# A change to a kernel

A Trainium2 kernel in raw Bass. Each change is traced through the code before it is run; then its result is given, and at the end why.

## The inputs

From the reference program:

~~~python
kernel_name = 'mk_lm_tower_d2_tok_ids1024_r4_16020e'
~~~

The reference program's inputs, by name, type and shape:

~~~text
x: int32 [16, 256]
L0_tok_W_E: float32 [50257, 256]
L0_attn_ln1_g: float32 [256]
L0_attn_ln1_b: float32 [256]
L0_attn_ln2_g: float32 [256]
L0_attn_ln2_b: float32 [256]
L0_attn_Wr: float32 [256, 256]
L0_attn_Ww: float32 [256, 256]
L0_attn_Wk: float32 [256, 256]
L0_attn_Wv: float32 [256, 256]
L0_attn_Wo: float32 [256, 256]
L0_attn_time_decay: float32 [256]
L0_attn_time_first: float32 [256]
L0_attn_Wkey: float32 [1024, 256]
L0_attn_Wval: float32 [256, 1024]
L0_attn_Wrec: float32 [256, 256]
L0_ffn_W1: float32 [8, 256, 1024]
L0_ffn_b1: float32 [8, 1024]
L0_ffn_W2: float32 [8, 1024, 256]
L0_ffn_b2: float32 [8, 256]
L0_ffn_Wr: float32 [256, 8]
L0_ffn_br: float32 [8]
L1_attn_Wk: float32 [256, 256]
L1_attn_Wr: float32 [256, 256]
L1_attn_Wo: float32 [256, 256]
L1_attn_time_decay: float32 [256]
L1_attn_time_first: float32 [256]
L1_ffn_n1_w: float32 [256]
L1_ffn_n2_w: float32 [256]
L1_ffn_wq: float32 [256, 256]
L1_ffn_wk: float32 [256, 256]
L1_ffn_wv: float32 [256, 256]
L1_ffn_wo: float32 [256, 256]
L1_ffn_qn_w: float32 [16]
L1_ffn_kn_w: float32 [16]
L1_ffn_gate_w: float32 [4, 256]
L1_ffn_e0_up: float32 [512, 256]
L1_ffn_e0_down: float32 [256, 512]
L1_ffn_e1_w1: float32 [512, 256]
L1_ffn_e1_w2: float32 [512, 256]
L1_ffn_e1_down: float32 [256, 512]
L1_ffn_e2_l1: float32 [512, 256]
L1_ffn_e2_l2: float32 [512, 512]
L1_ffn_e2_l3: float32 [512, 512]
L1_ffn_e2_l4: float32 [256, 512]
L1_ffn_e3_down: float32 [256, 256]
L1_ffn_e3_up: float32 [512, 256]
L1_ffn_e3_out: float32 [256, 512]
~~~

## The kernel

This version passes the check below. Parts that the changes do not touch are left out, as marked.

~~~python
import concourse.bass as bass
from concourse import mybir
from contextlib import ExitStack
F32 = mybir.dt.float32
BF16 = mybir.dt.bfloat16
I32 = mybir.dt.int32
U32 = mybir.dt.uint32
ALU = mybir.AluOpType
ACT = mybir.ActivationFunctionType
AX = mybir.AxisListType
P = 128
BATCH, SEQ, D = 16, 256, 256
N = BATCH * SEQ
KC = D // P
TT = 512
EPS1 = 1.1920929e-07
TILES = N // TT
# ... lines 18 to 22 left out
F0 = 1024
OFF_A = {}
_at = 0
for _name, _k, _n in (("Ww", D, D), ("Wk", D, D), ("Wv", D, D), ("Wr", D, D), ("Wo", D, D),
                      ("Wrec", D, D), ("Wkey", D, F0), ("Wval", F0, D)):
# ... lines 28 to 33 left out
HEADS, HD = 16, 16
ZERO = 64
DZ = D - ZERO
E1, HID = 4, 512
OFF_C = {}
_at = 0
for _name, _k, _n in (("Wk", D, D), ("Wr", D, D), ("Wo", D, D),
                      ("wqk", D, 2 * D), ("wv", D, D), ("wo", D, DZ),
                      ("e0_up", D, HID), ("e0_down", HID, DZ),
                      ("e1_w1", D, HID), ("e1_w2", D, HID), ("e1_down", HID, DZ),
                      ("e2_l1", D, HID), ("e2_l2", HID, HID), ("e2_l3", HID, HID), ("e2_l4", HID, DZ),
                      ("e3_down", D, D), ("e3_up", D, HID), ("e3_out", HID, DZ)):
# ... lines 46 to 48 left out
PIECES = E0 * TILES
PIECE_E, PIECE_C = COLS_E // TILES, COLS_C // PIECES
# ... lines 51 to 59 left out
class Steps:
    def __init__(self, eng, count):
        self.eng, self.count = eng, count
    def begin(self, t):
        self.t, self.n = t, 0
    def done(self, ins):
        ins.then_inc(self.count.sem, 1)
        self.n += 1
    def settle(self):
        self.eng.wait_ge(self.count.sem, self.count.at(self.t, self.n))
    def end(self):
        assert self.n == self.count.per, (self.n, self.count.per)
class Chip:
    pass
def phase_load(nc, c):
    CH = 1024
    NCH = COLS_A // CH
    with ExitStack() as x:
        stage = x.enter_context(nc.sbuf_tensor("stage_a", [P, NCH, CH], F32))
# ... lines 79 to 87 left out
        def _(sp):
            for dst, src in ((c.tok, c.i["tok"]), (c.vec, c.i["vec"]), (c.b1, c.i["b1"]),
# ... lines 90 to 93 left out
            for k in range(NCH):
                sp.dma_start(stage[:, k, :], c.i["WA"][:, k * CH:(k + 1) * CH]).then_inc(s_w[k], 16)
            sp.wait_ge(s_v, 8 * 16)
        @block.scalar
        def _(act):
            act.wait_ge(s_v, 8 * 16)
            act.activation(c.dec[:, 0:4], c.vec[:, VEC["decay0"]:VEC["decay0"] + 4], ACT.Exp).then_inc(s_d, 1)
            for k in range(NCH):
                act.wait_ge(s_w[k], 16)
                act.activation(c.WA_hi[:, k * CH:(k + 1) * CH], stage[:, k, :], ACT.Copy).then_inc(s_hi, 1)
        @block.vector
        def _(dve):
# ... lines 106 to 116 left out
            for w, rest, parts in zip(c.rw, c.rw_rest, c.rw3):
                dve.tensor_copy(parts[:, 0, :], w[:, :]).then_inc(s_p, 1)
            for n, (w, rest, parts) in enumerate(zip(c.rw, c.rw_rest, c.rw3)):
                dve.wait_ge(s_p, 2)
                dve.tensor_tensor(rest[:, :], w[:, :], parts[:, 0, :], ALU.subtract).then_inc(s_p, 1)
            for n, (w, rest, parts) in enumerate(zip(c.rw, c.rw_rest, c.rw3)):
                dve.wait_ge(s_p, 4)
                dve.tensor_copy(parts[:, 1, :], rest[:, :]).then_inc(s_p, 1)
            for n, (w, rest, parts) in enumerate(zip(c.rw, c.rw_rest, c.rw3)):
                dve.wait_ge(s_p, 6)
                dve.tensor_tensor(parts[:, 2, :], rest[:, :], parts[:, 1, :], ALU.subtract).then_inc(s_p, 1)
            for k in range(NCH):
                dve.wait_ge(s_hi, k + 1)
                dve.tensor_tensor(c.WA_lo[:, k * CH:(k + 1) * CH], stage[:, k, :],
# ... lines 131 to 150 left out
ORDER_A = "ag c0 bx b0 d0 b1 c1 b2 c2 z0 c3 z1 a0 c4 an c5 c6 a1".split()
def phase_a(nc, c):
    KA, KF, KB = 5, 14, 20
    with ExitStack() as x:
        def sb(name, shape, dt=F32):
            return x.enter_context(nc.sbuf_tensor("a_" + name, shape, dt))
        def count(name, per):
            return Count(x.enter_context(nc.semaphore("a_" + name)), per)
        fb = [x.enter_context(nc.psum_tensor(f"a_front{k}", [P, TT], F32)) for k in range(4)]
        bb = [x.enter_context(nc.psum_tensor(f"a_back{k}", [P, TT], F32)) for k in range(4)]
        emb, h0, x1, xn = (sb(n, [P, SUB * D]) for n in ("emb", "h0", "x1", "xn"))
        fst, bst = sb("fst", [P, SUB, 6]), sb("bst", [P, SUB, 6])
        fmv, bmv = sb("fmv", [P, SUB, 2]), sb("bmv", [P, SUB, 2])
        frs, brs = sb("frs", [P, 6, SUB]), sb("brs", [P, 2, SUB])
# ... lines 165 to 176 left out
        f_var, f_rstd = count("f_var", 1), count("f_rstd", 1)
        b_var, b_rstd = count("b_var", 2), count("b_rstd", 2)
        f_pool, b_pool = count("f_pool", 6), count("b_pool", 2)
        xn_ready, xnT = count("xn_ready", 1), count("xnT", KC)
# ... lines 181 to 191 left out
        a_steps, f_steps, b_steps = count("a_steps", KA), count("f_steps", KF), count("b_steps", KB)
        W = {n: (o, w) for n, (o, w) in OFF_A.items()}
        def wslice(part, name, kc, lo, n):
            o, w = W[name]
            return part[:, o + kc * w + lo:o + kc * w + lo + n]
        def braid(*stages):
            for o in ORDER_A:
                for stage in stages:
                    if o in stage:
                        stage[o]()
        def run(eng, A, B, C, D):
            braid(A(0))
            braid(A(1), B(0))
            braid(A(2), B(1), C(0))
            with eng.Fori(1, TILES - 2) as t:
                braid(A(t + 2), B(t + 1), C(t), D(t - 1))
            braid(B(TILES - 1), C(TILES - 2), D(TILES - 3))
            braid(C(TILES - 1), D(TILES - 2))
            braid(D(TILES - 1))
        block = x.enter_context(nc.Block())
        @block.gpsimd
        def _(pool):
# ... lines 214 to 223 left out
            def stage_a(t):
# ... lines 225 to 239 left out
                def a0():
                    v, a, r1, b_, d_, r2 = (fmv[:, :, 1],) + tuple(frs[:, k, :] for k in range(5))
                    steps = ((a, v, c.eps[:, 0:SUB], ALU.add), (r1, a, c.eps[:, 4:4 + SUB], ALU.pow),
                             (b_, r1, r1, ALU.mult), (d_, b_, v, ALU.mult), (a, d_, c.eps[:, 0:SUB], ALU.add))
                    pool.wait_ge(f_var.sem, f_var.at(t))
# ... lines 245 to 249 left out
                    pool.tensor_tensor(frs[:, 5, :], r1, r2, ALU.mult).then_inc(f_rstd.sem, 1)
# ... lines 251 to 262 left out
            def stage_c(t):
                def b0():
                    rstd(bmv, brs, b_var, b_rstd, b_pool, t, 0)
                def b1():
# ... lines 267 to 279 left out
                return {"c0": b0, "c1": b1, "c2": low(0, 1), "c3": low(2, 3), "c4": low(4, 5), "c5": low(6, 7), "c6": b6}
            run(pool, stage_a, stage_b, stage_c, lambda t: {})
        @block.scalar
        def _(act):
# ... lines 284 to 299 left out
            def stage_b(t):
# ... lines 301 to 316 left out
                return {"b0": exps(0), "b1": exps(1), "z0": fz(0), "z1": fz(1)}
            def stage_c(t):
                def b1():
                    affine(bb[2:4], yf, yhi, VEC["ln2_g"], VEC["ln2_b"], xn2T, y_hi, y_lo, t)
                def relus(*ks):
                    def f():
                        if ks[0] == 0:
                            for j in range(2):
                                act.wait_ge(rec_ps.sem, rec_ps.at(t, j + 1))
                                act.activation(tr2[:, j * TT:(j + 1) * TT], bb[j][:, :], ACT.Tanh,
                                               scale=0.5).then_inc(tr2_ready.sem, 1)
                        for k in ks:
                            act.wait_ge(up_ps.sem, up_ps.at(t, k + 1))
                            act.wait_ge(sq_ready.sem, sq_ready.at(t, max(k - 1, 0)))
                            act.activation(u[:, k % 2, :], bb[2 + k % 2][:, :], ACT.Relu).then_inc(u_ready.sem, 1)
# ... lines 332 to 336 left out
                return {"c1": b1, "c2": relus(0, 1), "c3": relus(2, 3), "c4": relus(4, 5), "c5": relus(6, 7)}
            def stage_d(t):
                def b7():
                    for k in range(KC):
                        act.wait_ge(xmT.sem, xmT.at(t, k + 1))
                        act.activation(c.xT_hi[:, bass.ds(t * TT + k * N, TT)], bb[2 + k][:, :],
# ... lines 343 to 346 left out
        def _(dve):
            SA, F, S = Steps(dve, a_steps), Steps(dve, f_steps), Steps(dve, b_steps)
            def norm(S, src, dst, st, mv, rs, var, rstd, t, n, ready=None):
                S.settle()
                for s in range(SUB):
                    S.done(dve.bn_stats(st[:, s, :], src[:, s * D:(s + 1) * D]))
                S.settle()
                S.done(dve.tensor_copy(c.scr[:, 0:1], c.scr[:, 1:2]))
                for s in range(SUB):
                    i = dve.bn_aggr(mv[:, s, :], st[:, s, :])
                i.then_inc(var.sem, 1)
                dve.wait_ge(rstd.sem, rstd.at(t, n + 1))
                for s in range(SUB):
                    i = dve.tensor_scalar(dst[:, s * D:(s + 1) * D], src[:, s * D:(s + 1) * D], mv[:, s, 0:1],
                                          rs[:, 1, s:s + 1], ALU.subtract, ALU.mult)
                    if ready is None or s < SUB - 1:
                        S.done(i)
                if ready is not None:
                    i.then_inc(ready.sem, 1)
            def stage_a(t):
                def a0():
                    SA.begin(t)
# ... lines 369 to 372 left out
                    for s in range(SUB):
                        SA.done(dve.bn_stats(fst[:, s, :], h0[:, s * D:(s + 1) * D]))
                    SA.settle()
                    SA.done(dve.tensor_copy(c.scr[:, 0:1], c.scr[:, 1:2]))
                    for s in range(SUB):
                        i = dve.bn_aggr(fmv[:, s, :], fst[:, s, :])
                    i.then_inc(f_var.sem, 1)
                    SA.end()
                def an():
                    dve.wait_ge(f_rstd.sem, f_rstd.at(t))
                    for s in range(SUB):
                        i = dve.tensor_scalar(xn[:, s * D:(s + 1) * D], h0[:, s * D:(s + 1) * D], fmv[:, s, 0:1],
                                              frs[:, 5, s:s + 1], ALU.subtract, ALU.mult)
                    i.then_inc(xn_ready.sem, 1)
                return {"a0": a0, "an": an}
            def stage_b(t):
                def bx():
                    F.begin(t)
                    dve.wait_ge(x2_ready.sem, x2_ready.at(t, 0))
                    for s in range(SUB):
                        dve.tensor_scalar(x1[:, s * D:(s + 1) * D], h0[:, s * D:(s + 1) * D], fmv[:, s, 0:1],
                                          frs[:, 1, s:s + 1], ALU.subtract, ALU.mult).then_inc(x1_ready.sem, 1)
# ... lines 395 to 415 left out
                def fz(k):
                    def f():
# ... lines 418 to 425 left out
                        if k == KC - 1:
                            F.end()
                    return f
                return {"bx": bx, "b0": recur(0), "b1": recur(1), "z0": fz(0), "z1": fz(1)}
            def stage_c(t):
                def b0():
                    S.begin(t)
                    dve.wait_ge(x1_ready.sem, x1_ready.at(t))
                    for j in range(2):
                        q = slice(j * TT, (j + 1) * TT)
                        dve.wait_ge(o_ps.sem, o_ps.at(t, j + 1))
                        dve.tensor_tensor(x2[:, q], x1[:, q], bb[j][:, :], ALU.add).then_inc(x2_ready.sem, 1)
                    dve.wait_ge(x2_ready.sem, x2_ready.at(t))
                    norm(S, x2, xn2, bst, bmv, brs, b_var, b_rstd, t, 0, xn2_ready)
                def b6():
                    dve.wait_ge(tr2_ready.sem, tr2_ready.at(t))
                    dve.wait_ge(val_ps.sem, val_ps.at(t))
                    for j in range(2):
                        q = slice(j * TT, (j + 1) * TT)
                        dve.scalar_tensor_tensor(mix[:, q], tr2[:, q], 1.0, bb[j][:, :], ALU.add,
# ... lines 446 to 452 left out
                    norm(S, hs, mix, bst, bmv, brs, b_var, b_rstd, t, 1, xm_ready)
                    S.done(dve.tensor_copy(c.h[:, bass.ds(t * SUB * D, SUB * D)], hs[:, :]))
                    S.end()
                return {"c0": b0, "c6": b6}
            def stage_d(t):
                def b7():
                    for k in range(KC):
                        at = bass.ds(t * TT + k * N, TT)
                        dve.wait_ge(xm_hi.sem, xm_hi.at(t, k + 1))
                        dve.tensor_tensor(c.xT_lo[:, at], bb[2 + k][:, :], c.xT_hi[:, at],
# ... lines 463 to 466 left out
        def _(pe):
# ... lines 468 to 488 left out
            def stage_a(t):
                def a1():
                    pe.wait_ge(xn_ready.sem, xn_ready.at(t))
                    pe.wait_ge(tr_ready.sem, tr_ready.at(t, 0))
                    transposes(xn, fb, xnT)
                return {"a1": a1}
            def stage_b(t):
                def f2():
# ... lines 497 to 513 left out
                return {"b0": f2, "b1": f3, "b2": f4}
            def stage_c(t):
                def b0():
# ... lines 517 to 519 left out
                    for s in range(SUB):
                        m = token_major(bb[s // 2][:, (s % 2) * D:(s % 2 + 1) * D], "Wo", s, zhi, zlo)
                        if s % 2:
                            m.then_inc(o_ps.sem, 1)
                def b1():
                    pe.wait_ge(xn2_ready.sem, xn2_ready.at(t))
                    pe.wait_ge(xm_lo.sem, xm_lo.at(t, 0))
                    transposes(xn2, bb[2:4], xn2T)
                def up(k):
                    if k >= 2:
                        pe.wait_ge(u_ready.sem, u_ready.at(t, k - 1))
                    feature_major(bb[2 + k % 2], "Wkey", k, yhi, ylo, up_ps, None, None)
                def down(k):
# ... lines 533 to 537 left out
                    for s in range(SUB):
                        for j, (wp, xp) in enumerate(((c.WA_hi, khi), (c.WA_lo, khi), (c.WA_hi, klo))):
                            m = pe.matmul(bb[s // 2][:, (s % 2) * D:(s % 2 + 1) * D], xp[:, k, s * P:(s + 1) * P],
# ... lines 541 to 545 left out
                def b2():
# ... lines 547 to 549 left out
                    for s in range(SUB):
                        m = token_major(bb[s // 2][:, (s % 2) * D:(s % 2 + 1) * D], "Wrec", s, yhi, ylo)
# ... lines 552 to 565 left out
                return {"c0": b0, "c1": b1, "c2": b2, "c3": pairs(0), "c4": pairs(2), "c5": pairs(4), "c6": b6}
            def stage_d(t):
                def b7():
                    pe.wait_ge(xm_ready.sem, xm_ready.at(t))
                    pe.wait_ge(u_ready.sem, u_ready.at(t))
                    transposes(mix, bb[2:4], xmT)
                return {"d0": b7}
            run(pe, stage_a, stage_b, stage_c, stage_d)
def phase_b(nc, c):
    with ExitStack() as x:
        def sb(name, shape, dt=F32):
            return x.enter_context(nc.sbuf_tensor("b_" + name, shape, dt))
        def count(name, per, base=0):
            return Count(x.enter_context(nc.semaphore("b_" + name)), per, base)
# ... lines 580 to 582 left out
        stage = [sb(f"stage{j}", [P, PIECE_E + PIECE_C]) for j in range(2)]
        b1 = [sb(f"b1_{p}", [P, HC0]) for p in range(2)]
        f = sb("f", [P, 4, TT])
        b2 = sb("b2", [P, E0 * D])
        rb = x.enter_context(nc.psum_tensor("b_logits", [P, TILES * SUB * E0], F32))
        lg, ex, sel, m8 = (f[:, j, 0:TILES * SUB * 8].rearrange("p (s e) -> p s e", e=8) for j in range(4))
        rsum = sb("rsum", [P, 2, TILES * SUB])
        lg_ps, lg_shift, lg_exp, w_ready, b2_in = (count(n, 1) for n in ("lg_ps", "lg_shift", "lg_exp", "w_ready", "b2_in"))
        r_steps = count("r_steps", TILES * SUB + 6)
# ... lines 592 to 598 left out
        def run(eng, step, begin=None):
            def expert(e, par, more):
                if begin:
                    begin(e, par)
                with eng.Fori(0, TILES // 2) as tp:
                    for j in range(2):
                        step(e, par, tp, j, more)
            with eng.Fori(0, E0 // 2 - 1) as pair:
# ... lines 607 to 612 left out
        def _(sp):
            sp.dma_start(b2[:, :], c.i["b2"].partition_broadcast(P)).then_inc(b2_in.sem, 16)
            for p in range(TILES):
                if p >= 2:
                    sp.wait_ge(w_lo.sem, p - 1)
                sp.dma_start(stage[p % 2][:, :], c.i["WP"][p, :, :]).then_inc(landed[p % 2].sem, 16)
            def step(e, par, tp, j, more):
                if more:
                    g = e * TILES + tp * 2 + (TILES + j)
                    sp.wait_ge(w_lo.sem, g - 1)
                    sp.dma_start(stage[j][:, :], c.i["WP"][bass.ds(g, 1), :, :].rearrange("g p n -> (g p) n")
# ... lines 624 to 626 left out
        def _(act):
            def high(buf, j, piece, piece_c):
                act.activation(c.WC_hi[:, bass.ds(piece_c * PIECE_C, PIECE_C)], stage[j][:, PIECE_E:], ACT.Copy)
                act.activation(buf[:, bass.ds(piece * PIECE_E, PIECE_E)], stage[j][:, 0:PIECE_E],
                               ACT.Copy).then_inc(w_hi.sem, 1)
            for p in range(TILES):
# ... lines 633 to 637 left out
            def step(e, par, tp, j, more):
                g = e * TILES + tp * 2 + j
                for k in range(HC0):
# ... lines 641 to 644 left out
                    if k == HC0 - 1 and more:
                        act.wait_ge(landed[j].sem, (e * (TILES // 2) + tp + (TILES // 2 + 1)) * 16)
                    act.activation(f[:, k % 4, :], ub[k % 4][:, :], ACT.Gelu, bias=b1[par][:, k:k + 1])
                    act.activation(ghi[:, k, :], ub[k % 4][:, :], ACT.Gelu,
                                   bias=b1[par][:, k:k + 1]).then_inc(g_hi.sem, 1)
                if more:
                    high(W_hi[1 - par], j, tp * 2 + j, g + TILES)
            run(act, step)
        @block.vector
        def _(dve):
            def low(hi, lo, j, piece, piece_c):
                q = bass.ds(piece_c * PIECE_C, PIECE_C)
                dve.tensor_tensor(c.WC_lo[:, q], stage[j][:, PIECE_E:], c.WC_hi[:, q], ALU.subtract)
                q = bass.ds(piece * PIECE_E, PIECE_E)
                dve.tensor_tensor(lo[:, q], stage[j][:, 0:PIECE_E], hi[:, q], ALU.subtract).then_inc(w_lo.sem, 1)
            dve.memset(c.scr[:, 0:1], 0.0).then_inc(g_lo.sem, 1)
            dve.memset(c.scr[:, 1:2], 0.0).then_inc(out_used.sem, 1)
            R = Steps(dve, r_steps)
            R.begin(0)
            dve.wait_ge(lg_ps.sem, 1)
            R.done(dve.tensor_tensor(lg[:, :, :], rb[:, :].rearrange("p (s e) -> p s e", e=E0),
                                     c.br[:, :].unsqueeze(1).to_broadcast([P, TILES * SUB, E0]), ALU.add))
            R.settle()
            for s in range(TILES * SUB):
                R.done(dve.max(m8[:, s, :], lg[:, s, :]))
            R.settle()
            R.done(dve.tensor_tensor(sel[:, :, :], lg[:, :, :], m8[:, :, 1:2].to_broadcast([P, TILES * SUB, E0]),
                                     ALU.is_ge))
            R.settle()
            dve.tensor_tensor(lg[:, :, :], lg[:, :, :], m8[:, :, 0:1].to_broadcast([P, TILES * SUB, E0]),
# ... lines 675 to 684 left out
            R.done(dve.tensor_tensor(c.w0[:, :].rearrange("p (s e) -> p s e", e=E0), sel[:, :, :],
                                     rsum[:, 1, :].unsqueeze(2).to_broadcast([P, TILES * SUB, E0]), ALU.mult))
            R.settle()
            R.end()
            for p in range(1, TILES):
# ... lines 690 to 692 left out
            def begin(e, par):
                dve.tensor_copy(b1[par][:, :], c.b1[:, bass.ds(e * HC0, HC0)]).then_inc(b1_ready.sem, 1)
            def step(e, par, tp, j, more):
                g = e * TILES + tp * 2 + j
# ... lines 697 to 700 left out
                if more:
                    dve.wait_ge(w_hi.sem, g + (TILES + 1))
                    low(W_hi[1 - par], W_lo[1 - par], j, tp * 2 + j, g + TILES)
# ... lines 704 to 716 left out
            run(dve, step, begin)
        @block.tensor
        def _(pe):
            for s in range(TILES * SUB):
# ... lines 721 to 725 left out
            def step(e, par, tp, j, more):
                g = e * TILES + tp * 2 + j
# ... lines 728 to 748 left out
                pe.wait_ge(w_lo.sem, (e + 1) * TILES)
# ... lines 750 to 756 left out
            run(pe, step)
def heads_order(b, fill):
    steps = []
    for h in range(HEADS):
        steps.append("S%d" % (b * HEADS + h))
        if h >= 2:
            steps.append("V%d" % (b * HEADS + h - 2))
        if h in fill:
# ... lines 765 to 774 stand in the diff
    VW = HD + 1
    with ExitStack() as x:
        def sb(name, shape, dt=F32):
            return x.enter_context(nc.sbuf_tensor("c_" + name, shape, dt))
        def count(name, per):
            return Count(x.enter_context(nc.semaphore("c_" + name)), per)
        fb = [x.enter_context(nc.psum_tensor(f"c_front{k}", [P, TT], F32)) for k in range(4)]
        bb = [x.enter_context(nc.psum_tensor(f"c_back{k}", [P, TT], F32)) for k in range(4)]
        room = [c.xT_hi[:, :].bitcast(F32), c.xT_lo[:, :].bitcast(F32)]
        at = [0, 0]
        def reuse(n, which):
# ... lines 786 to 788 left out
        h2 = sb("h2", [P, SUB * D])
        xn = sb("xn", [P, SUB * D])
        fst, fmv, frs = sb("fst", [P, SUB, 6]), sb("fmv", [P, SUB, 2]), sb("frs", [P, 5, SUB])
# ... lines 792 to 821 left out
        hid_hi = [sb(f"hid_hi{n}", [P, HID // P, TT], BF16) for n in range(3)]
        hid_lo = [sb(f"hid_lo{n}", [P, HID // P, TT], BF16) for n in range(3)]
        g = sb("g", [P, 2, TT])
        sl, sl2 = sb("sl", [P, TT]), sb("sl2", [P, TT])
# ... lines 826 to 829 left out
        f_var, f_rstd, f_pool = count("f_var", 2), count("f_rstd", 2), count("f_pool", 6)
        b_var, b_rstd, b_pool = count("b_var", 1), count("b_rstd", 1), count("b_pool", 3)
        xn_ready, xnT, x_hi, x_lo = count("xn_ready", 3), count("xnT", 3 * KC), count("x_hi", 3 * KC), count("x_lo", 3 * KC)
        k_ps, r_ps, kv_ready, tr_ready = (count(n, KC) for n in ("k_ps", "r_ps", "kv_ready", "tr_ready"))
        arg_ready, exp_ready, z_ready, z_hi, z_lo = (count(n, KC) for n in ("arg_ready", "exp_ready", "z_ready", "z_hi", "z_lo"))
        o_ps, h2_ready = count("o_ps", 2), count("h2_ready", 2)
        qk_ps, v_ps, qk_sq, v_hi, v_lo, ss_ready, q_rstd, _, q_stack, k_stack = (
            count(n, SUB * m) for n, m in (("qk_ps", 1), ("v_ps", 1), ("qk_sq", 1), ("v_hi", 1), ("v_lo", 1),
                                           ("ss_ready", 1), ("q_rstd", 1), ("q_pool", 0), ("q_stack", 1), ("k_stack", 1)))
        qkT_ps, qkT_ready = count("qkT_ps", 2 * SUB), count("qkT_ready", 2 * SUB)
        S_ps, mx_ready = count("S_ps", 12 * SEQS), count("mx_ready", 12 * SEQS)
        np_ready, negT_ps, negT_ready = (count(n, SEQS) for n in ("np_ready", "negT_ps", "negT_ready"))
        P_ps, p_f, p_hi, p_lo, pv_ps = (count(n, HEADS * SEQS) for n in ("P_ps", "p_f", "p_hi", "p_lo", "pv_ps"))
        ou_ready = count("ou_ready", 2 * SEQS)
        ao_ps, h3_ready = count("ao_ps", 2), count("h3_ready", 1)
        yn_ready, ynT, y_hi, y_lo = count("yn_ready", 1), count("ynT", KC), count("y_hi", KC), count("y_lo", KC)
        lg_ps, lg_ready, lg_shift, lg_exp = (count(n, 1) for n in ("lg_ps", "lg_ready", "lg_shift", "lg_exp"))
        f_steps, b_steps = count("f_steps", KF), count("b_steps", KB)
        stored, set_up = count("stored", 16), count("set_up", 1)
        HC = HID // P
        UPS = {}
        for n, (name, src, ks_, dst, cs) in enumerate((
                ("e2_l1", None, KC, 0, HC), ("e0_up", None, KC, 2, HC), ("e2_l2", 0, HC, 1, HC),
                ("e2_l3", 1, HC, 0, HC), ("e3_down", None, KC, 2, KC), ("e3_up", 2, KC, 1, HC))):
            UPS[name] = (src, ks_, dst, cs)
        WORK = [("up", "e2_l1"), ("up", "e0_up"), ("up", "e2_l2"), ("down", "e0_down", 0, 2),
                ("up", "e2_l3"), ("up", "e3_down"), ("up", "e3_up"), ("down", "e2_l4", 2, 0),
                ("gated", None), ("down", "e3_out", 3, 1), ("down", "e1_down", 1, 0)]
        first_up, first_hid, first_down, nu, nh, nd = {}, {}, {}, 0, 0, 0
        hid_of = {}
        for w in WORK:
# ... lines 861 to 863 left out
            elif w[0] == "gated":
                first_up["e1"], first_hid["e1"] = nu, nh
                nu, nh = nu + 2 * HC, nh + HC
# ... lines 867 to 869 left out
        NU, NH, ND = nu, nh, nd
# ... lines 871 to 874 left out
        gate_th, gate_sl = count("gate_th", HC), count("gate_sl", HC)
        hi_ready, lo_ready = count("hi_ready", NH), count("lo_ready", NH)
        down_ps, down_used = count("down_ps", ND), count("down_used", ND * SUB)
        CHUNKS = [(w, k) for w in WORK for k in range(UPS[w[1]][3] if w[0] == "up" else HC)]
# ... lines 879 to 886 left out
                    steps["w%d" % n] = lambda w=w, k=k: down(*w[1:], k)
            return steps
        order = ORDER_C.split()
        assert sum(int(o) for o in order if o.isdigit()) == len(CHUNKS), len(CHUNKS)
        ORDER, n = [], 0
        for o in order:
            if o.isdigit():
                ORDER += ["w%d" % (n + j) for j in range(int(o))]
# ... lines 895 to 911 stand in the diff
            return [8 * ((n - 8) // 2) + n % 2 + 2 * j for j in range(4)]
        def W(part, name, k, lo, n):
            o, w = OFF_C[name]
            return part[:, o + k * w + lo:o + k * w + lo + n]
        block = x.enter_context(nc.Block())
        @block.sync
        def _(sp):
            with sp.Fori(0, TILES) as t:
# ... lines 920 to 923 left out
            sp.wait_ge(stored.sem, 16 * TILES)
        @block.gpsimd
        def _(pool):
# ... lines 927 to 939 left out
            def front(t):
                def both_norms():
                    v, a, r1, b_, d_, r2 = (fmv[:, :, 1],) + tuple(frs[:, k, :] for k in range(5))
                    steps = ((a, v, c.eps[:, 0:SUB], ALU.add), (r1, a, c.eps[:, 4:4 + SUB], ALU.pow),
                             (b_, r1, r1, ALU.mult), (d_, b_, v, ALU.mult), (a, d_, c.eps[:, 8:8 + SUB], ALU.add))
                    pool.wait_ge(f_var.sem, f_var.at(t, 2))
                    for k, (o, p_, q, op) in enumerate(steps):
                        pool.tensor_tensor(o, p_, q, op).then_inc(f_pool.sem, 1)
                        pool.wait_ge(f_pool.sem, f_pool.at(t, k + 2))
                    pool.tensor_tensor(r2, a, c.eps[:, 4:4 + SUB], ALU.pow).then_inc(f_rstd.sem, 1)
                def low(n):
                    def f():
                        for k in range(KC):
                            pool.wait_ge(x_hi.sem, x_hi.at(t, n * KC + k + 1))
                            pool.tensor_tensor(xlo[:, k, :], xf[:, k, :], xhi[:, k, :],
                                               ALU.subtract).then_inc(x_lo.sem, 1)
                    return f
                def qnorm(s):
                    def f():
                        pool.wait_ge(ss_ready.sem, ss_ready.at(t, s + 1))
                        if s >= 2 or not isinstance(t, int) or t > 0:
                            pool.wait_ge(k_stack.sem, k_stack.at(t, s - 1))
                        pool.tensor_tensor(qrs[:, s % 2, :], ms[:, s % 2, :],
                                           c.eps[:, 4:5].to_broadcast([P, 2 * HEADS]), ALU.pow).then_inc(q_rstd.sem, 1)
                    return f
                def low_weights(n):
                    def f():
                        pool.wait_ge(p_hi.sem, p_hi.at(t, n + 1))
                        pool.tensor_tensor(pl[:, n % PB, :], pf[:, n % PB, :], ph[:, n % PB, :],
                                           ALU.subtract).then_inc(p_lo.sem, 1)
                    return f
                return {"f0": lambda: rstd(fmv, frs, f_var, f_rstd, f_pool, t, 0, 0, True), "f1": low(0),
                        "f5": both_norms, "f6": low(1), "f13": low(2), **{"Q%d" % s: qnorm(s) for s in range(SUB)},
                        **{"S%d" % n: low_weights(n) for n in range(SEQS * HEADS)}}
            def back(t):
                def low(h, dst, k):
                    pool.wait_ge(hi_ready.sem, hi_ready.at(t, h + 1))
                    pool.tensor_tensor(hid_lo[dst][:, k, :], g[:, h % 2, :], hid_hi[dst][:, k, :],
                                       ALU.subtract).then_inc(lo_ready.sem, 1)
                def b1():
                    for k in range(KC):
                        pool.wait_ge(y_hi.sem, y_hi.at(t, k + 1))
                        pool.tensor_tensor(ylo[:, k, :], yf[:, k, :], yhi[:, k, :], ALU.subtract).then_inc(y_lo.sem, 1)
                return {"b0": lambda: rstd(bmv, brs, b_var, b_rstd, b_pool, t, 0, 0, False), "b1": b1,
                        **chunks(up=lambda name, k: low(first_hid[name] + k, UPS[name][2], k),
                                 gated=lambda k: low(first_hid["e1"] + k, 0, k))}
            run(pool, front, back)
        @block.scalar
        def _(act):
# ... lines 989 to 995 left out
            def front(t):
# ... lines 997 to 1012 left out
                def f2():
# ... lines 1014 to 1061 left out
                return {"f1": split(0, None), "f2": f2, "R0": exps(0), "Z0": zsplit(0), "R1": exps(1), "Z1": zsplit(1),
                        "f6": split(1, VEC["n1_w"]), "f13": split(2, None),
# ... lines 1064 to 1066 left out
            def back(t):
                def b1():
                    halves(bb[2:4], yf, yhi, VEC["n2_w"], ynT, y_hi, y_lo, t, 0, 0)
                    act.wait_ge(lg_shift.sem, lg_shift.at(t))
                    act.activation(pr[:, :, :], lg[:, :, :], ACT.Exp).then_inc(lg_exp.sem, 1)
                def gelu(name, k):
                    u, h, dst = first_up[name] + k, first_hid[name] + k, UPS[name][2]
                    act.wait_ge(up_ps.sem, up_ps.at(t, u + 1))
                    act.wait_ge(lo_ready.sem, lo_ready.at(t, max(h - 1, 0)))
                    act.activation(g[:, h % 2, :], bb[2 + u % 2][:, :], ACT.Gelu)
                    act.activation(hid_hi[dst][:, k, :], bb[2 + u % 2][:, :], ACT.Gelu).then_inc(hi_ready.sem, 1)
                def gated(k):
                    u, h = first_up["e1"] + 2 * k, first_hid["e1"] + k
                    act.wait_ge(up_ps.sem, up_ps.at(t, u + 1))
                    act.activation(sl[:, :], bb[2][:, :], ACT.Tanh, scale=0.5).then_inc(gate_th.sem, 1)
                    act.wait_ge(gate_sl.sem, gate_sl.at(t, k + 1))
                    act.activation(hid_hi[0][:, k, :], g[:, h % 2, :], ACT.Copy).then_inc(hi_ready.sem, 1)
                return {"b1": b1, **chunks(up=gelu, gated=gated)}
            run(act, front, back)
        @block.vector
        def _(dve):
            F, B = Steps(dve, f_steps), Steps(dve, b_steps)
            def norm(S, src, dst, st, mv, rs, var, rstd, t, n, centred, ready, own=None):
                S.settle()
                for s in range(SUB):
                    S.done(dve.bn_stats(st[:, s, :], src[:, s * D:(s + 1) * D]))
                S.settle()
                S.done(dve.tensor_copy(c.scr[:, 0:1], c.scr[:, 1:2]))
                for s in range(SUB):
                    i = dve.bn_aggr(mv[:, s, :], st[:, s, :])
                i.then_inc(var.sem, 1)
                dve.wait_ge(rstd.sem, rstd.at(t, n + 1))
                if own is not None:
                    for s in range(SUB):
                        q = slice(s * D, (s + 1) * D)
                        i = dve.tensor_scalar(src[:, q], src[:, q], mv[:, s, 0:1], rs[:, 1, s:s + 1],
                                              ALU.subtract, ALU.mult)
                    S.done(i)
                    S.settle()
                    rs = own
                for s in range(SUB):
                    a = (mv[:, s, 0:1], rs[:, 1, s:s + 1], ALU.subtract, ALU.mult) if centred else \
                        (rs[:, 1, s:s + 1], None, ALU.mult)
                    i = dve.tensor_scalar(dst[:, s * D:(s + 1) * D], src[:, s * D:(s + 1) * D], *a)
                i.then_inc(ready.sem, 1)
# ... lines 1112 to 1114 left out
            dve.memset(vh[:, :, :, HD:VW], 1.0).then_inc(set_up.sem, 1)
            dve.memset(qs[:, :, 3 * HD:], 0.0).then_inc(set_up.sem, 1)
            dve.memset(ks[:, :, 3 * HD:], 0.0).then_inc(set_up.sem, 1)
            dve.memset(below[:, :, :], 0.0).then_inc(set_up.sem, 1)
            dve.memset(nstack[:, :, :], 0.0).then_inc(set_up.sem, 1)
            dve.wait_ge(set_up.sem, 8)
            for e in range(1, E1):
                dve.memset(below[:, e, 0:e], 1.0).then_inc(set_up.sem, 1)
            dve.wait_ge(set_up.sem, 8 + E1 - 1)
            def front(t):
                here = bass.ds(t * SUB * D, SUB * D)
                def f0():
                    F.begin(t)
                    dve.wait_ge(yn_ready.sem, yn_ready.at(t, 0))
                    dve.tensor_copy(c.scr[:, 0:1], c.scr[:, 1:2])
                    F.done(dve.tensor_copy(h2[:, :], c.h[:, here]))
                    norm(F, h2, xn, fst, fmv, frs, f_var, f_rstd, t, 0, True, xn_ready)
                def seqs(a, n=SEQ):
                    return a.rearrange("p (b n) -> p b n", b=SEQS)
                def recur_args(k):
                    def f():
                        w, u = c.dec[:, 4 + k:5 + k], c.vec[:, VEC["first1"] + k:VEC["first1"] + k + 1]
                        dve.wait_ge(kv_ready.sem, kv_ready.at(t, k + 1))
                        for b in range(SEQS):
                            F.done(dve.tensor_tensor_scan(pp[:, b, 1:], w.to_broadcast([P, SEQ]),
                                                          kk[:, k, b * SEQ:(b + 1) * SEQ], -1e38, ALU.add, ALU.max))
                        F.settle()
                        before, now, K = pp[:, :, 0:SEQ], pp[:, :, 1:], seqs(kk[:, k, :])
                        F.done(dve.scalar_tensor_tensor(seqs(T[:, 0, :]), before, w, now, ALU.add, ALU.subtract))
                        F.done(dve.tensor_tensor(seqs(T[:, 1, :]), K, now, ALU.subtract))
                        F.done(dve.scalar_tensor_tensor(seqs(T[:, 4, :]), K, u, before, ALU.add, ALU.max))
                        F.settle()
                        F.done(dve.tensor_tensor(seqs(T[:, 2, :]), before, seqs(T[:, 4, :]), ALU.subtract))
# ... lines 1148 to 1183 left out
                def f5():
                    for j in range(2):
                        q = slice(j * TT, (j + 1) * TT)
                        dve.wait_ge(o_ps.sem, o_ps.at(t, j + 1))
                        dve.tensor_tensor(h2[:, q], h2[:, q], fb[2 + j][:, :], ALU.add).then_inc(h2_ready.sem, 1)
                    dve.wait_ge(h2_ready.sem, h2_ready.at(t))
                    dve.tensor_copy(c.scr[:, 0:1], c.scr[:, 1:2])
                    F.done(dve.tensor_copy(c.h[:, here], h2[:, :]))
                    norm(F, h2, xn, fst, fmv, frs, f_var, f_rstd, t, 1, False, xn_ready, frs[:, 3:5, :])
# ... lines 1193 to 1206 left out
                def stack(s):
                    def f():
# ... lines 1209 to 1213 left out
                        for j in range(2):
                            part = heads[:, j * HEADS:(j + 1) * HEADS, :]
                            F.done(dve.tensor_tensor(part, part, c.qkw2[:, j * HD:(j + 1) * HD].unsqueeze(1)
# ... lines 1217 to 1260 left out
                def output(b):
                    def f():
# ... lines 1263 to 1265 left out
                        for q in range(2):
                            o = xn[:, (2 * b + q) * D:(2 * b + q + 1) * D].rearrange("p (h d) -> p h d", h=HEADS)
# ... lines 1268 to 1271 left out
                        if b == SEQS - 1:
                            i.then_inc(xn_ready.sem, 1)
                    return f
                def f13():
                    for j in range(2):
                        dve.wait_ge(ao_ps.sem, ao_ps.at(t, j + 1))
                        q = h2[:, j * TT:(j + 1) * TT].rearrange("p (s d) -> p s d", s=2)[:, :, ZERO:]
# ... lines 1279 to 1281 left out
                    dve.tensor_tensor(c.h[:, here], c.h[:, here], h2[:, :], ALU.add).then_inc(h3_ready.sem, 1)
                    F.end()
                return {"f0": f0, "A0": recur_args(0), "R0": recur(0), "Z0": z_low(0), "A1": recur_args(1),
                        "R1": recur(1), "Z1": z_low(1), "f5": f5, "f13": f13,
# ... lines 1286 to 1288 left out
            def back(t):
                def b0():
                    B.begin(t)
                    dve.wait_ge(h3_ready.sem, h3_ready.at(t))
                    norm(B, h2, yn, bst, bmv, brs, b_var, b_rstd, t, 0, False, yn_ready)
                def b1():
                    dve.wait_ge(lg_ps.sem, lg_ps.at(t))
                    dve.tensor_copy(pr[:, :, :], bb[0][:, 0:SUB * E1].rearrange("p (s e) -> p s e", s=SUB)
# ... lines 1297 to 1330 left out
                    B.done(dve.tensor_reduce(lg[:, :, :], gt[:, :, :, :], AX.X, ALU.add))
                    B.settle()
                    B.done(dve.scalar_tensor_tensor(wt[:, :, :], lg[:, :, :], 2.0, pr[:, :, :], ALU.is_lt, ALU.mult))
                    B.settle()
                    B.done(dve.tensor_reduce(r1[:, 0, :], wt[:, :, :], AX.X, ALU.add))
                    B.settle()
                    B.done(dve.tensor_scalar(r1[:, 1, :], r1[:, 0, :], 1e-8, None, ALU.add))
                    B.settle()
                    B.done(dve.reciprocal(r1[:, 3, :], r1[:, 1, :]))
                    B.settle()
                    B.done(dve.tensor_tensor(wt[:, :, :], wt[:, :, :], over(3), ALU.mult))
                    B.settle()
                def gated(k):
                    h, u = first_hid["e1"] + k, first_up["e1"] + 2 * k
                    dve.wait_ge(gate_th.sem, gate_th.at(t, k + 1))
                    B.done(dve.scalar_tensor_tensor(sl2[:, :], sl[:, :], 1.0, bb[2][:, :], ALU.add, ALU.mult))
                    B.settle()
                    dve.wait_ge(up_ps.sem, up_ps.at(t, u + 2))
# ... lines 1349 to 1354 stand in the diff
                    d = first_down[name]
                    dve.wait_ge(down_ps.sem, down_ps.at(t, d + 1))
                    dve.wait_ge(down_used.sem, down_used.at(t, d * SUB))
                    for s in range(SUB):
                        q = bass.ds((t * SUB + s) * D + ZERO, DZ)
# ... lines 1360 to 1367 stand in the diff
        def _(pe):
            PARTS = ((0, 0), (1, 0), (0, 1))
            WC = (c.WC_hi, c.WC_lo)
            def feature_major(bank, name, e, xs, kc=KC, lo_wait=None):
                for j, (wp, xp) in enumerate(PARTS):
                    if j == 2 and lo_wait is not None:
                        pe.wait_ge(*lo_wait)
                    for k in range(kc):
                        m = pe.matmul(bank[:, :], W(WC[wp], name, k, e * P, P), xs[xp][:, k, :],
# ... lines 1377 to 1391 left out
            def front(t):
                def f1():
                    pe.wait_ge(xn_ready.sem, xn_ready.at(t, 1))
                    pe.wait_ge(x_hi.sem, x_hi.at(t, 0))
                    transposes(xn, fb, xnT)
                def f2():
# ... lines 1398 to 1403 left out
                def f5():
# ... lines 1405 to 1411 left out
                def f6():
                    pe.wait_ge(xn_ready.sem, xn_ready.at(t, 2))
                    transposes(xn, fb, xnT)
# ... lines 1415 to 1512 left out
                def f13():
                    pe.wait_ge(xn_ready.sem, xn_ready.at(t, 3))
                    transposes(xn, fb, xnT)
# ... lines 1516 to 1521 left out
                return {"f1": f1, "f2": f2, "f5": f5, "f6": f6, "f13": f13,
# ... lines 1523 to 1526 left out
            def back(t):
                def b1():
                    pe.wait_ge(yn_ready.sem, yn_ready.at(t))
                    pe.wait_ge(gate_sl.sem, gate_sl.at(t, 0))
                    transposes(yn, bb[2:4], ynT)
# ... lines 1532 to 1534 left out
                    for s in range(SUB):
                        for n, (xp, p, k) in enumerate((xp, p, k) for xp, ps in ((yhi, 3), (ylo, 2))
                                                       for p in range(ps) for k in range(KC)):
                            m = pe.matmul(bb[0][:, s * E1:(s + 1) * E1], xp[:, k, s * P:(s + 1) * P],
# ... lines 1539 to 1546 left out
                def up(name, k):
# ... lines 1548 to 1555 left out
                    feature_major(bb[2 + u % 2], name, k, xs, kc).then_inc(up_ps.sem, 1)
                def gated(k):
                    for j, name in enumerate(("e1_w1", "e1_w2")):
                        u = first_up["e1"] + 2 * k + j
                        free(u)
                        feature_major(bb[2 + u % 2], name, k, (yhi, ylo)).then_inc(up_ps.sem, 1)
                def down(name, e, src, k):
# ... lines 1563 to 1570 left out
                    for s in range(SUB):
                        for j, (wp, xp) in enumerate(PARTS):
                            xs = (hid_hi[src], hid_lo[src])[xp]
                            m = pe.matmul(bb[s // 2][:, (s % 2) * D:(s % 2) * D + DZ], xs[:, k, s * P:(s + 1) * P],
                                          W(WC[wp], name, k, 0, DZ), start=(k == 0 and j == 0 and s % 2 == 0),
                                          stop=(k == HC - 1 and j == 2), skip_group_check=True)
                    if k == HC - 1:
                        m.then_inc(down_ps.sem, 1)
                return {"b1": b1, **chunks(up=up, gated=gated, down=down)}
            run(pe, front, back)
def program(nc, ins, out, upto="c"):
    c = Chip()
    c.i = ins
    with ExitStack() as x:
        def sb(name, shape, dt=F32):
            return x.enter_context(nc.sbuf_tensor(name, shape, dt))
        c.h = sb("h", [P, TILES * SUB * D])
        c.w0 = sb("w0", [P, TILES * SUB * E0])
        c.vec, c.dec = sb("vec", [P, NVEC]), sb("dec", [P, 6])
        c.b1, c.br = sb("b1", [P, E0 * HC0]), sb("br", [P, E0])
# ... lines 1591 to 1597 left out
        with ExitStack() as a:
            def sa(name, shape, dt=F32):
                return a.enter_context(nc.sbuf_tensor(name, shape, dt))
            c.tok, c.idx, c.zero_i = sa("tok_s", [P, TILES * SUB], I32), sa("idx", [P, SUB], I32), sa("zero_i", [P, SUB], I32)
# ... lines 1602 to 1629 left out
def layout(inputs):
    import numpy as np
    g = {k: np.asarray(v) for k, v in inputs.items()}
    a = {}
    a["tok"] = np.ascontiguousarray(g["x"].reshape(TILES * SUB, P).T)
# ... lines 1635 to 1640 left out
    a["b1"] = np.ascontiguousarray(g["L0_ffn_b1"].reshape(E0 * HC0, P).T)
# ... lines 1642 to 1648 left out
    w0 = w0.reshape(E0, P, TILES, PIECE_E).transpose(0, 2, 1, 3).reshape(PIECES, P, PIECE_E)
# ... lines 1650 to 1660 left out
    return {k: np.ascontiguousarray(v) for k, v in a.items()}
def kernel(**inputs):
# ... lines 1663 to 1666 left out
    ins = {n: nc.dram_tensor(f"in_{n}", list(a.shape), mybir.dt.from_np(a.dtype), kind="ExternalInput").ap()
           for n, a in arrays.items()}
    out = nc.dram_tensor("out", [N, D], F32, kind="ExternalOutput").ap()
    program(nc, ins, out)
    r = _run(nc, [{f"in_{n}": a for n, a in arrays.items()}], core_ids=[0])
    return r.results[0]["out"].reshape(BATCH, SEQ, D)
~~~

## The check

Each version is built for the chip and then run in the instruction-level simulator with its race detector on. The run must end, and the outputs must be finite and agree with the reference within bounds. A version can fail by a data race, a semaphore race, a deadlock, NaN or inf, wrong values, a read of memory that it has not written, or a refusal by the build. The simulator fills memory that was never written with NaN and refuses most reads of bytes that still belong to an earlier tile.

## Change 1, to the kernel above

~~~diff
--- before.py
+++ after.py
@@ -765,10 +765,10 @@
             steps.append(str(fill[h]))
     return " ".join(steps + ["V%d" % (b * HEADS + h) for h in (HEADS - 2, HEADS - 1)])
 ORDER_C = " ".join((
-    "b0 f0 b1 f1 1 f2 A0 3 R0 A1 4 Z0 R1 4 Z1 f5 6 f6 1 Q0 Q1 4 K0 T0 2 K1 T1 1 M0 N0",
+    "1 f2 A0 3 R0 A1 4 Z0 R1 4 Z1 f5 6 f6 1 Q0 Q1 4 K0 T0 2 K1 T1 1 M0 N0",
     heads_order(0, {3: 1, 7: 1, 11: 1, 15: 1}), "O0",
     "Q2 Q3 2 K2 T2 2 K3 T3 M1 N1",
-    heads_order(1, {1: 1, 3: 1, 5: 1, 7: 1, 9: 1, 11: 1, 13: 1, 15: 1}), "O1 f13"))
+    heads_order(1, {9: 1, 15: 1}), "O1 2 f13 b0 3 f0 1 b1 f1"))
 def phase_c(nc, c, out):
     KF, KB = 94, 28
     PB = 4
@@ -895,17 +895,27 @@
                 n += int(o)
             else:
                 ORDER.append(o)
-        def braid(front, back):
+        def braid(*stages):
             for o in ORDER:
-                for part in (front, back):
-                    if o in part:
-                        part[o]()
+                for stage in stages:
+                    if o in stage:
+                        stage[o]()
         def run(eng, front, back):
-            braid(front(0), {})
-            braid(front(1), back(0))
-            with eng.Fori(1, TILES - 1) as t:
-                braid(front(t + 1), back(t))
-            braid({}, back(TILES - 1))
+            def first(t):
+                return {o: f for o, f in front(t).items() if o in ("f0", "f1")}
+            def rest(t):
+                return {o: f for o, f in front(t).items() if o not in ("f0", "f1")}
+            def router(t):
+                return {o: f for o, f in back(t).items() if o in ("b0", "b1")}
+            def experts(t):
+                return {o: f for o, f in back(t).items() if o not in ("b0", "b1")}
+            braid(first(0))
+            braid(rest(0), router(0), first(1))
+            braid(experts(0), rest(1), router(1), first(2))
+            with eng.Fori(1, TILES - 2) as t:
+                braid(experts(t), rest(t + 1), router(t + 1), first(t + 2))
+            braid(experts(TILES - 2), rest(TILES - 1), router(TILES - 1))
+            braid(experts(TILES - 1))
         def group(n):
             if n < 8:
                 return [4 * (n // 2) + n % 2 + 2 * j for j in range(2)]
@@ -1349,6 +1359,8 @@
                     dve.wait_ge(lo_ready.sem, lo_ready.at(t, h - 1))
                     dve.scalar_tensor_tensor(g[:, h % 2, :], sl2[:, :], 0.5, bb[3][:, :], ALU.mult,
                                              ALU.mult).then_inc(gate_sl.sem, 1)
+                    if k == HC - 1:
+                        B.end()
                 def down(name, e, src, k):
                     if k < HC - 1:
                         return
@@ -1360,8 +1372,6 @@
                         dve.scalar_tensor_tensor(c.h[:, q], bb[s // 2][:, (s % 2) * D:(s % 2) * D + DZ],
                                                  wt[:, s, e:e + 1], c.h[:, q], ALU.mult,
                                                  ALU.add).then_inc(down_used.sem, 1)
-                    if d == ND - 1:
-                        B.end()
                 return {"b0": b0, "b1": b1, **chunks(gated=gated, down=down)}
             run(dve, front, back)
         @block.tensor
~~~

### Trace

1. The diff, hunk by hunk.
 - `ORDER_C`: `b0 f0 b1 f1` leave the head; the tail becomes `O1 2 f13 b0 3 f0 1 b1 f1`; the fill of the second group of heads drops from eight chunks to two.
 - `braid` takes any number of stages.
 - `run` splits front into `first` (f0, f1) and `rest`, and back into `router` (b0, b1) and `experts`. The loop is now `Fori(1, TILES - 2)` over experts(t), rest(t+1), router(t+1), first(t+2). This touches nearly every phase C semaphore and the buffers h2, xn, yn, wt, yhi, ylo and the banks fb, bb.
 - `B.end()` moves from the last `down` to the last `gated`.

2. Does the chunk assertion still hold? With HC = 4 and KC = 2 the WORK list gives 4+4+4+4+4+2+4+4+4+4+4 = 42. The order string gives 1+3+4+4+6+1+4+2+1 = 26, then 4 in the first heads, 2+2 between them, 2 in the second heads, and 2+3+1 at the end: 42. `assert sum(...) == len(CHUNKS)` holds.

3. Is every tile covered? TILES = 4096/512 = 8, so the loop is t = 1..5. first: 0, 1, 2, then 3..7. rest and router: 0, 1, then 2..6, then 7. experts: 0, then 1..5, then 6 and 7. Each stage meets each tile once, in rising order.

4. Can router(t+1) destroy what experts(t) needs? The gated chunks are w30..w33 and e1_down is w38..w41. b0 stands after w37, so its `yn` write touches nothing that the experts read. b1 stands after w41 on all engines; yhi and ylo have their last expert reader in w33, and `wt` is rewritten by DVE after the last `down`, behind b1's wait on `down_used`. PE b1 keeps `pe.wait_ge(gate_sl.sem, gate_sl.at(t, 0))` ahead of its transposes into `bb[2:4]`. The waits that guard `bb[0]` for the logits are in left-out lines, but the order of last down followed by b1 is the one that stood before across iterations.

5. Can f0(t+2) overwrite `h2` or `xn` early? `dve.wait_ge(yn_ready.sem, yn_ready.at(t, 0))` with t+2 asks for the yn of tile t+1, which b0(t+1) gives, and b0 stands ahead of f0. b0's norm reads `h2` before that increment. The PE transposes of `xn` in f13 feed x_hi and the projections whose `ao_ps` the DVE f13... that phrase overstates: f13 on PE precedes b0, and DVE f13 waits `ao_ps`. PE issues its f13 transposes after `xn_ready.at(t, 3)`; whether ao_ps follows them is in lines 1516 to 1521, left out.

6. Cross-engine order of the tail: each engine uses the same ORDER and the same stage split, and each printed wait in b0, b1, f0 and f1 names a producer placed at the same or an earlier letter. No cycle shows there.

7. Now the `Steps` objects, which hold Python state. `begin(t)` sets `self.t` and `self.n`; `settle()` emits `wait_ge(count.sem, count.at(self.t, self.n))`. In phase C, `F.begin(t)` is called only in f0 and `B.begin(t)` only in b0. F.settle is used by `recur_args`, by norm in f5 and elsewhere in rest; B.settle is used by gated in experts. Do begin and settle still lie in the same trip of the loop?

8. Trace on DVE. `braid(first(0))`: F.t = 0. Next braid: rest(0) settles with 0, f13 calls `F.end()`, B.begin(0), then f0 of first(1) sets F.t = 1. Next braid: experts(0) gated uses B.t = 0, and its last chunk calls `B.end()` before b0 of tile 1, so the assertion on 28 is not disturbed. rest(1) uses F.t = 1, B.begin(1), then first(2) sets F.t = 2. All correct so far.

9. The loop body is emitted once, with t held by the loop. Its first DVE use of F is A0 of rest(t+1), emitted while F.t is the Python integer 2. So every `F.settle()` of rest in the body is a wait for `f_steps.at(2, n)`, a constant. `F.begin(t+2)` comes only later in the body, after f13. Likewise gated in experts(t) settles with B.t = 1, a constant.

10. First trip, t = 1: rest(2) with F.t = 2 and experts(1) with B.t = 1. Right.
 Second trip, t = 2: rest(3) should wait for counts in tile 3, that is, 94 above what is emitted. f_steps has already passed the whole of tile 2 (94 increments per tile) and f0 of tile 3, so `at(2, n)` is met at once. Each settle in rest is then empty.

11. What does an empty settle expose? In `recur_args(0)` the two `tensor_tensor_scan` instructions write `pp[:, b, 1:]`, F.settle follows, then `scalar_tensor_tensor(seqs(T[:, 0, :]), before, w, now, ...)` reads `pp`, then T[:, 4, :] is written and read after another F.settle. All are on DVE. The Trainium skill's VectorE page says the DRAIN does not make a same-engine read after write safe; stale values were measured, and a semaphore removes them. `kv_ready` is waited before the scans and covers `kk`, not `pp`. So nothing orders the scan's write with the reads of `pp` in the second trip. The gated path has the same hole at t = 2: `sl2` is written, B.settle is empty, and only `up_ps`, an increment by PE, stands before the read of `sl2`.

12. After the loop, F.t is the loop's t + 2 and B.t is t + 1, used outside the loop by rest(7) and experts(6). If the register held 6 by then, F would ask for tile 8's counts and hang; if it held 5, the values would be right. The code printed does not settle which, nor whether the builder rejects such a use. This lies later in execution than trip t = 2.

13. Weighing: space, banks, chunk count and the cross-engine order of the tail look sound on the printed lines. The certain fault is the stale `Steps.t` captured across trips: from t = 2 on, DVE reads `pp`, `T` and `sl2` with no effective wait on their writers. The forecast is a data race reported in the second loop trip, at gated or recur_args. A hang or a refusal over the loop variable used after the loop ranks second.

Verdict before the run: it fails with a data race (chance of passing: 4 in 100).

### Result

The version failed with a data race.

~~~text
RaceCondition: Single-core race (core 0)
READ(c_pp) without proper synchronization with prior op WRITE(c_pp) which is DVE instruction #2591, but this READ is only synchronized with DVE instructions through #2590.
Prior Instruction I-10218 : DVE TensorScalarPtr wait:S[c_kv_ready]>=R[DVE_tmp_10215] out=[dt.float32@c_pp_set+1:[[514, 128], [1, 256]]] in=[dt.float32@dec_set+4:[[6, 128], [0, 256]], -100000000000000000000000000000000000000, dt.float32@xT_hi_set+1024:[[4096, 128], [1, 256]]] op0=AluOpType.add reverse0=False op1=AluOpType.max reverse1=False apply_transpose=False is_tensor_scalar_addr=False is_scalar_tensor_tensor=True is_tensor_tensor_scan=True negate_second_output=False  update:S[c_f_steps]++1
Current Instruction I-10221 : DVE TensorScalarPtr wait:S[c_f_steps]>=196 out=[dt.float32@xT_lo_set:[[4096, 128], [1, 512]]] in=[dt.float32@c_pp_set:[[514, 128], [257, 2], [1, 256]], dt.float32@dec_set+4:[[6, 128], [1, 1]], dt.float32@c_pp_set+1:[[514, 128], [257, 2], [1, 256]]] op0=AluOpType.add reverse0=False op1=AluOpType.subtract reverse1=False apply_transpose=False is_tensor_scalar_addr=False is_scalar_tensor_tensor=True is_tensor_tensor_scan=False negate_second_output=False  update:S[c_f_steps]++1
~~~

## Trying a fix

Steps 9 to 11 found this: I-10221's `c_f_steps>=196` is 2·94+8, the frozen tile 2, so write #2591 (I-10218) to `c_pp` goes uncovered. Both split stages need their own tile: `recur_args` opens `rest`'s settles, and `gated` has the same slip with `B`.

~~~diff
--- before.py
+++ after.py
@@ -1144,4 +1144,5 @@
                 def recur_args(k):
                     def f():
+                        F.t = t
                         w, u = c.dec[:, 4 + k:5 + k], c.vec[:, VEC["first1"] + k:VEC["first1"] + k + 1]
                         dve.wait_ge(kv_ready.sem, kv_ready.at(t, k + 1))
@@ -1352,4 +1353,5 @@
                     B.settle()
                 def gated(k):
+                    B.t = t
                     h, u = first_hid["e1"] + k, first_up["e1"] + 2 * k
                     dve.wait_ge(gate_th.sem, gate_th.at(t, k + 1))
~~~

Each `rest` now settles on its own tile, and each `gated` likewise, inside the loop and after it. `n` still carries over from `f0` and `b1`, so the totals 94 and 28 stand, and no increment is added. The remaining risk is a second fault in the left-out waits on banks or buffers that the first race hid. The relative order of the stages keeps that risk moderate. Chance of passing: 83 in 100.

The patched version passed the check.

The run confirms the patch as a whole; it was not run on a chip. It cures the fault: each settle in `rest` and `gated` asks for the count of its own tile. The regrouped stages and `ORDER_C` stay as changed, and no wait or increment is added. No run tested the line `B.t = t` alone, so that hunk rests on the code. The printed code shows no other place to mend.

## Why change 1 failed

The rule is in the code: `settle` bakes the Python field `self.t` into its wait when it is emitted. Before the change, f0 and A0 of a tile shared one braid, as did b0 and the gated chunks, which kept the field fresh.

Whether a chip returns wrong data is unclear: the VectorE page says one intervening DVE op removes the measured staleness. The b = 1 scan lies between the named pair, but the next DVE instruction reads that scan's own results too, with no DVE op between.

The trace in hindsight. The forecast was right. Steps 9 and 10 decided it, and both hold. False in step 11: "only `up_ps`, an increment by PE, stands before the read of `sl2`"; `dve.wait_ge(lo_ready.sem, lo_ready.at(t, h - 1))` stands there too, a Pool count that does not order `sl2` either. The stale gated settle is a second fault by the code; no run showed it, since in the body A0 stands after chunk w0 and ahead of the gated chunks w30 to w33, and the message names A0's read. Step 12's doubt about values used after the loop stays unsettled by the message; the patched version lacks it, since `F.t` and `B.t` are set again to 7 and 6 there. Steps 4 and 5 leaned partly on left-out lines.

To carry over. When stages of a software pipeline are regrouped around a loop emitted once, check at every emitted wait that the builder object holding the tile index was last set to that wait's own tile. For a wait in the loop body, that setting must itself be emitted earlier in the body; a value set only before the loop is a constant in every trip.
